# A change to a kernel

A Trainium2 kernel in raw Bass. Each change is traced through the code before it is run; then its result is given, and at the end why.

## The kernel

This version passes the check below. Parts that the changes do not touch are left out, as marked.

~~~python
from contextlib import ExitStack
import numpy as np
import concourse.bass as bass
from concourse import mybir
F32 = mybir.dt.float32
I32 = mybir.dt.int32
U32 = mybir.dt.uint32
BF16 = mybir.dt.bfloat16
I16 = mybir.dt.int16
U16 = mybir.dt.uint16
ALU = mybir.AluOpType
ACT = mybir.ActivationFunctionType
# ... lines 13 to 17 left out
P = 125
T = N // P
# ... lines 20 to 26 left out
REAL = -(-E // CH)
HEADS = 4
# ... lines 29 to 34 left out
VB = 4
# ... lines 36 to 45 left out
        self.nc, self.a, self.out, self.phase = nc, a, out, 0
    def row(self, name):
        return self.a[name].rearrange("(o d) -> o d", o=1)
def round_up(a, b):
    return -(-a // b) * b
VT = round_up(REAL + T - 1, VB)
# ... lines 52 to 57 stand in the diff
def tiles_of_batch(engine, tile_of_visit, k, tiles):
    return [engine.value_load(tile_of_visit[0:1, ds(k * VB + i, 1)], min_val=0, max_val=tiles - 1) for i in range(VB)]
RING = 8
KEPT_RING = 4
def early_gathers(env, pool):
    for k in range(KEPT_RING):
# ... lines 64 to 68 left out
class Gather:
    def __init__(self, env, ph, batches):
        self.env, self.batches = env, batches
# ... lines 72 to 76 left out
        for s in range(KEPT_RING):
            env.gathered_base[s] += 16 * VB * len(range(s, batches, KEPT_RING))
    def gpsimd(self, pool):
        for k in range(KEPT_RING, self.batches):
# ... lines 81 to 84 left out
    def sync(self, sp):
        for k in range(self.batches):
            self.wait(sp, k)
            sp.dma_start(self.env.v_kept[k], self.rows[:, k % KEPT_RING, :, D:2 * D]).then_inc(self.kept[k % KEPT_RING], 16)
        for s in range(KEPT_RING):
            sp.wait_ge(self.kept[s], 16 * len(range(s, self.batches, KEPT_RING)))
# ... lines 91 to 94 left out
        self.env = env
# ... lines 96 to 110 left out
def sb(env, stack, name, shape, dt=F32):
    return stack.enter_context(env.nc.sbuf_tensor(f"{name}_{env.phase}", shape, dt))
def ps(env, stack, name, shape, dt=F32):
    return stack.enter_context(env.nc.psum_tensor(f"{name}_{env.phase}", shape, dt))
class Visits:
    def __init__(self, env, st, name, width, count, per_quad, keyed):
# ... lines 117 to 120 left out
        self.tile = sb(env, st, f"{name}_tile", [1, self.visits], I32)
        self.slot = sb(env, st, f"{name}_slot", [1, self.visits], I32)
        self.upto = sb(env, st, f"{name}_upto", [1, self.visits], I32)
        self.need = sb(env, st, f"{name}_need", [1, QUADS, per_quad], I32)
def setup_phase(env, a):
    nc = env.nc
    ph = Phase(env)
    with ExitStack() as st:
        rows_i = sb(env, st, "rows_i", [QUADS, 4, CHUNKS, CH], I32)
        rows_f = sb(env, st, "rows_f", [QUADS, 4, CHUNKS, CH])
        unit_max = {n: sb(env, st, f"unit_max{n}", [QUADS, n]) for n in (4, 2)}
        unit_id = {n: sb(env, st, f"unit_id{n}", [QUADS, n]) for n in (4, 2)}
        iota_i = sb(env, st, "iota_i", [128, VT_PAD], I32)
        part_i = sb(env, st, "part_i", [128, 1], I32)
# ... lines 135 to 140 stand in the diff
        key = sb(env, st, "key", [128, 4])
        cmp = [sb(env, st, f"cmp{j}", [128, -(-c // 128), v]) for j, (_, _, c, v, _) in enumerate(passes)]
        tile_bc = [sb(env, st, f"tile_bc{j}", [128, v]) for j, (_, _, _, v, _) in enumerate(passes)]
        unit_bc = [sb(env, st, f"unit_bc{j}", [128, v]) for j, (_, _, _, v, _) in enumerate(passes)]
        sel = [sb(env, st, f"sel{j}", [QUADS, n, v]) for j, (n, _, _, v, _) in enumerate(passes)]
        behind = sb(env, st, "behind", [QUADS, 2])
        wide_i = sb(env, st, "wide_i", [128, BX], I32)
# ... lines 148 to 151 left out
        block_src = sb(env, st, "block_src", [128, BV, BCHUNKS], I32)
        block_part = sb(env, st, "block_part", [128, BV, BCHUNKS], I32)
# ... lines 154 to 158 left out
        bank = [ps(env, st, f"bank{j}", [128, 512]) for j in range(8)]
# ... lines 160 to 166 left out
        with nc.Block() as block:
# ... lines 168 to 187 left out
            def _(pool):
# ... lines 189 to 192 left out
                pool.iota(iota_i[:], [[1, VT_PAD]], base=0, channel_multiplier=0).then_inc(made, 1)
                pool.iota(part_i[:], [[0, 1]], base=0, channel_multiplier=1).then_inc(made, 1)
                pool.memset(env.ones[:], 1.0).then_inc(made, 1)
                pool.memset(env.ident[:], 0.0).then_inc(made, 1)
                pool.iota(wide_i[:], [[1, BX]], base=0, channel_multiplier=0).then_inc(made, 1)
# ... lines 198 to 201 left out
            def _(v):
                n_step = [0]
                def done(ins):
                    n_step[0] += 1
                    ins.then_inc(step, 1)
                    v.wait_ge(step, n_step[0])
                v.wait_ge(made, 6)
                done(v.tensor_copy(env.iota[:], iota_i[:]))
# ... lines 210 to 212 left out
                for n in (4, 2):
                    for c in range(n):
                        done(v.tensor_scalar(unit_id[n][:, c:c + 1], part, float(n), float(c), ALU.mult, ALU.add))
                for j, (n, width, count, visits, out) in enumerate(passes):
                    done(v.tensor_scalar(edges_t[j][:], env.iota[0:QUADS, 0:count], float(width), None, ALU.mult))
                done(v.tensor_scalar(fours[:], env.iota[0:QUADS, 0:32], 4.0, 4.0, ALU.mult, ALU.add))
# ... lines 219 to 228 left out
                for j, (n, width, count, visits, out) in enumerate(passes):
                    ins = v.tensor_tensor(ahead[j][:], edges_t[j][:].unsqueeze(1).to_broadcast([QUADS, n, count]),
                                          unit_max[n][:].unsqueeze(2).to_broadcast([QUADS, n, count]), ALU.is_gt)
# ... lines 232 to 235 left out
                for j, (n, width, count, visits, out) in enumerate(passes):
                    for s, (w0, m) in enumerate(sets[j]):
                        at = key_col[j] + s
                        done(v.tensor_scalar(key[0:m, at:at + 1], bank[0][0:m, at:at + 1], env.part[0:m, :], float(w0),
                                             ALU.add, ALU.add))
                        ins = v.tensor_scalar(cmp[j][0:m, s, :], env.iota[0:m, 0:visits], key[0:m, at:at + 1], None, ALU.is_ge)
                    ins.then_inc(compared, 1)
                done(v.tensor_reduce(behind[:], ahead[2][:], AX.X, ALU.add))
                done(v.scalar_tensor_tensor(out=behind[:], in0=behind[:], scalar=-1.0, in1=unit_id[2][:], op0=ALU.mult, op1=ALU.add))
                done(v.tensor_scalar(behind[:], behind[:], float(NW), None, ALU.add))
# ... lines 246 to 251 stand in the diff
                    ins.then_inc(selected, 1)
                    if out is not None:
                        done(v.tensor_copy(out[0:1, 0:visits], tile_bc[j][0:1, :]))
                done(v.tensor_scalar(env.pairs.upto[:], unit_bc[2][0:1, :], 1.0, None, ALU.add))
                v.wait_ge(chunk_values, 1)
                done(v.scalar_tensor_tensor(out=env.rel_dst[:], in0=tile_bc[0][:], scalar=float(-P), in1=bank[4][:, 0:VT_PAD],
# ... lines 258 to 262 left out
                for c in range(2):
                    done(v.scalar_tensor_tensor(out=rel_w[:, :, c], in0=tile_bc[2][:], scalar=float(-WN), in1=bank[1 + c][:, 0:nv],
                                                op0=ALU.mult, op1=ALU.add))
                done(v.tensor_scalar(in_a[:], rel_w[:], 0.0, None, ALU.is_ge))
                done(v.scalar_tensor_tensor(out=in_b[:], in0=rel_w[:], scalar=float(WN), in1=in_a[:], op0=ALU.is_lt, op1=ALU.mult))
                for c in range(2):
                    done(v.scalar_tensor_tensor(out=in_a[:, :, c], in0=bank[(3, 0)[c]][:, 0:nv], scalar=float(WN),
# ... lines 270 to 277 left out
                done(v.tensor_copy(env.pairs.slot[:], bank[7][0:1, 0:env.pairs.visits]))
# ... lines 279 to 281 left out
                done(v.tensor_tensor(block_same[:, 1:BV], tile_bc[1][:, 1:BV], tile_bc[1][:, 0:BV - 1], ALU.is_equal))
# ... lines 283 to 290 left out
                for c in range(BCHUNKS):
                    done(v.scalar_tensor_tensor(out=block_key[:, :, c], in0=tile_bc[1][:], scalar=float(-BW), in1=bank[1 + c][:, 0:BV],
                                                op0=ALU.mult, op1=ALU.add))
                done(v.tensor_scalar(block_in[:], block_key[:], 0.0, None, ALU.is_ge))
                done(v.scalar_tensor_tensor(out=block_in[:], in0=block_key[:], scalar=float(BW), in1=block_in[:], op0=ALU.is_lt,
                                            op1=ALU.mult))
                done(v.scalar_tensor_tensor(out=block_high[:], in0=block_high[:], scalar=float(BW), in1=block_key[:], op0=ALU.mult,
# ... lines 298 to 345 left out
def stats_phase(env, x, mean=None, rstd=None):
# ... lines 347 to 349 left out
    with ExitStack() as st:
# ... lines 351 to 354 left out
        summed, whole, rooted, step = ph.sem(), ph.sem(), ph.sem(), ph.sem()
        with nc.Block() as block:
# ... lines 357 to 363 left out
            def _(v):
                with v.Fori(0, T) as t:
                    v.bn_stats(moments[:, ds(t, 1), :], x[:, ds(t, 1), :]).then_inc(summed, 1)
                v.wait_ge(summed, T)
# ... lines 368 to 493 left out
def project_phase(env, w, bias, cols, kind, out_table=None):
    nc = env.nc
    ph = Phase(env)
    banks = -(-cols // 512)
    with ExitStack() as st:
# ... lines 499 to 512 left out
        with nc.Block() as block:
# ... lines 514 to 533 left out
            def _(v):
# ... lines 535 to 538 left out
                with v.Fori(0, G) as g:
# ... lines 540 to 546 left out
                    for i in range(GT):
                        t = g * GT + i
                        v.wait_ge(multiplied, t + 1 + GT)
                        for b in range(banks):
                            s = slice(b * 512, min(cols, b * 512 + 512))
                            here = prod[0:P, i % 2, b, 0:s.stop - s.start]
# ... lines 553 to 591 left out
            def _(act):
# ... lines 593 to 595 left out
                with act.Fori(0, G) as g:
                    for i in range(GT):
# ... lines 598 to 605 left out
                        else:
                            act.activation(x_t[:, i].rearrange("p k n -> p (k n)"), turned[:, i % 2, 0:K2 * P],
                                           ACT.Copy).then_inc(x_t_ready, 1)
def make_hits(v, env, out, key_of_edge, width, k):
    return v.tensor_tensor(out, env.iota[:, 0:width].unsqueeze(1).to_broadcast([128, VB, width]),
                           key_of_edge[:, ds(k * VB, VB)].unsqueeze(2).to_broadcast([128, VB, width]), ALU.is_equal)
def score_phase(env):
    nc = env.nc
    ph = Phase(env)
    batches = VT // VB
    with ExitStack() as st:
# ... lines 617 to 619 left out
        hit = sb(env, st, "hit", [128, SLOTS, VB, 128])
# ... lines 621 to 630 left out
        hits_made, turned, turned_copied, multiplied, q_copied, summed, scored = [ph.sem() for _ in range(7)]
        with nc.Block() as block:
# ... lines 633 to 641 left out
            def _(v):
# ... lines 643 to 646 left out
                def hits(k, slot):
                    make_hits(v, env, hit[:, slot], env.rel_dst, 128, k)
                    make_hits(v, env, hit_type[:, slot], env.type64, R64, k).then_inc(hits_made, 1)
                hits(0, 0)
                hits(1, 1)
                def one_batch(k, slot, lap):
# ... lines 653 to 658 left out
                    v.tensor_tensor(terms[:].rearrange("p v (h d) -> p v h d", h=HEADS), k_rows,
                                    rel.unsqueeze(2).to_broadcast([128, VB, HEADS, HD]), ALU.add).then_inc(gather.freed, 1)
                    v.wait_ge(gather.freed, k + 1)
                    v.wait_ge(q_copied, k + (1 + SLOTS))
                    v.tensor_tensor(terms[:], terms[:], q_rows[:, slot], ALU.mult).then_inc(summed, 1)
                    v.wait_ge(summed, k + 1)
# ... lines 665 to 669 left out
            def _(pe):
                pe.wait_ge(rel_scaled, 1)
                def turn(k, slot):
                    pe.wait_ge(hits_made, k + 1)
# ... lines 674 to 693 left out
            def _(act):
                act.sem_inc(turned_copied, 1)
                act.sem_inc(q_copied, SLOTS)
                def copy(k, slot):
# ... lines 698 to 701 left out
                    act.activation(type_t[:, slot], ps_type[0:R64, :], ACT.Copy).then_inc(turned_copied, 1)
                copy(0, 0)
                def one_batch(k, slot, lap):
# ... lines 705 to 708 left out
                    act.activation(q_rows[:, slot], ps_q[:, slot % 2], ACT.Copy).then_inc(q_copied, 1)
# ... lines 710 to 713 left out
def weights_phase(env):
# ... lines 715 to 719 left out
    with ExitStack() as st:
# ... lines 721 to 739 left out
        def of_runs(ap):
            return ap[:, 0:VT, :].rearrange("p (r i) h -> p i h r", i=SPAN)
        with nc.Block() as block:
# ... lines 743 to 771 left out
            def _(act):
                act.activation(score_runs[:], of_runs(env.scores), ACT.Copy).then_inc(in_runs, 1)
                for g, (lo, n) in enumerate(groups):
                    act.wait_ge(turned, g + 1)
                    act.activation(score[:, lo * 128:(lo + n) * 128], score_ps[:, g, 0:n * 128], ACT.Copy).then_inc(score_out, 1)
# ... lines 777 to 781 left out
            def _(v):
                n_step = [0]
                def done(ins):
                    n_step[0] += 1
                    ins.then_inc(step, 1)
                    v.wait_ge(step, n_step[0])
                v.tensor_copy(key_runs[:], env.rel_dst[:, 0:VT].rearrange("p (r i) -> p i r", i=SPAN).unsqueeze(2).to_broadcast(
# ... lines 789 to 796 left out
                done(v.tensor_tensor(gap[:, 1:length], key[:, 1:length], key[:, 0:length - 1], ALU.is_equal))
# ... lines 798 to 812 left out
                done(v.tensor_tensor(runs[:, :, 1:RUNS], first.rearrange("p (h r) -> p h r", h=HEADS)[:, :, 1:RUNS],
                                     last.rearrange("p (h r) -> p h r", h=HEADS)[:, :, 0:RUNS - 1], ALU.is_equal))
# ... lines 815 to 834 left out
VC = D + HEADS + 1
def attend_phase(env):
    nc = env.nc
    ph = Phase(env)
    batches = VT // VB
    deep = 8
    with ExitStack() as st:
        rows = sb(env, st, "v_rows", [128, deep, VB, D])
        hit = sb(env, st, "hit", [128, SLOTS, VB, 128])
# ... lines 844 to 850 stand in the diff
        with nc.Block() as block:
            @block.sync
            def _(sp):
                ph.clear_other()
                for k in range(batches):
                    if k >= deep:
                        sp.wait_ge(weighed, k - deep + 1)
                    sp.dma_start(rows[:, k % deep], env.v_kept[k]).then_inc(landed[k % deep], 16)
                    if k % SLOTS == 0 and deep < k <= deep + SLOTS * G:
                        g = (k - deep) // SLOTS - 1
                        sp.dma_start(env.rows[:, g * GT:(g + 1) * GT, :], env.kv_table[g * GN:(g + 1) * GN, D:2 * D].rearrange(
                            "(t p) d -> p t d", p=P)).then_inc(own_landed, 16)
                sp.wait_ge(own_landed, 16 * G)
# ... lines 864 to 870 stand in the diff
                    if k >= SLOTS:
                        pool.wait_ge(multiplied, k - SLOTS + 1)
                    pool.tensor_tensor(summand[:, slot, :, 0:D].rearrange("p v (h d) -> p v h d", h=HEADS),
                                       rows[:, k % deep].rearrange("p v (h d) -> p v h d", h=HEADS),
                                       env.scores[:, k * VB:(k + 1) * VB, :].unsqueeze(3).to_broadcast([128, VB, HEADS, HD]),
# ... lines 876 to 911 stand in the diff
                    act.activation(summand[:, k % SLOTS, :, D:D + HEADS], env.scores[:, k * VB:(k + 1) * VB, :], ACT.Copy).then_inc(copied, 1)
            @block.tensor
            def _(pe):
                for k in range(batches):
                    slot = k % SLOTS
# ... lines 917 to 926 stand in the diff
    def __init__(self, unit):
        self.unit, self.tiles = unit, unit // 128
        self.units = round_up((2 * N + 8 * (unit - 1)) // unit, 4)
        self.most = -(-N // unit)
        self.rows = self.units * unit
        self.parts = self.rows // 128
CUTS = {"L0": Cut(256), "L1": Cut(128)}
class Route:
    def __init__(self, env, st, ph, count_ps, cut):
        self.env, self.count_ps, self.cut, ne = env, count_ps, cut, 8
# ... lines 937 to 939 left out
        self.part_of_slot = sb(env, st, "part_of_slot", [P, 2, 2, T], I32)
# ... lines 941 to 945 left out
        self.both = sb(env, st, "both", [P, T, ne])
        self.earlier = sb(env, st, "earlier", [P, P])
# ... lines 948 to 954 left out
        self.slot = sb(env, st, "slot", [P, 2, T])
# ... lines 956 to 959 left out
        env, cols = self.env, T * self.ne
# ... lines 961 to 972 left out
    def vector(self, v, done, one_a, one_b, top, top2):
        env, ne = self.env, self.ne
        v.tensor_copy(env.gate_of_choice[:, 0, :], top[:])
        v.tensor_copy(env.gate_of_choice[:, 1, :], top2[:])
        done(v.tensor_scalar(self.earlier[:], env.iota[0:P, 0:P], env.part[0:P, :], None, ALU.is_gt))
# ... lines 978 to 993 left out
        done(v.tensor_scalar(self.limit[:], env.iota[0:P, 0:self.cut.most], float(self.cut.unit), None, ALU.mult))
        done(v.tensor_tensor(self.over[:], self.limit[:].unsqueeze(1).to_broadcast([P, ne, self.cut.most]),
                             total.unsqueeze(2).to_broadcast([P, ne, self.cut.most]), ALU.is_lt))
# ... lines 997 to 1005 left out
        done(v.tensor_tensor(self.ended[:], end[0:1, :].unsqueeze(1).to_broadcast([1, self.cut.units, ne]),
                             env.iota[0:1, 0:self.cut.units].unsqueeze(2).to_broadcast([1, self.cut.units, ne]), ALU.is_le))
        done(v.tensor_reduce(self.expert[:], self.ended[:], AX.X, ALU.add))
        done(v.tensor_scalar(self.expert[:], self.expert[:], float(ne - 1), None, ALU.min))
        done(v.tensor_copy(env.expert_of_unit[:, 0:self.cut.units], self.expert[:]))
        done(v.tensor_tensor(self.units[:], end[:], self.units[:], ALU.subtract))
        done(v.tensor_scalar(self.units[:], self.units[:], float(self.cut.unit), None, ALU.mult))
        done(v.tensor_tensor(self.in_tile[:], upto[:], self.in_tile[:], ALU.subtract))
        done(v.tensor_tensor(self.inside[:], self.inside[:], self.in_tile[:], ALU.add))
        done(v.tensor_tensor(self.inside[:], self.inside[:], self.units[:].unsqueeze(1).to_broadcast([P, T, ne]), ALU.add))
        for c, one in enumerate((one_a, one_b)):
            done(v.tensor_tensor(self.both[:], self.inside[:], one[:], ALU.mult))
            done(v.tensor_reduce(self.slot[:, c, :], self.both[:], AX.X, ALU.add))
        done(v.memset(env.slots[:], 0))
        done(v.tensor_copy(env.slots[0:P], self.slot[:]))
# ... lines 1021 to 1023 left out
        done(v.tensor_copy(self.tile[:], env.iota[0:P, 0:T]))
        for c in range(2):
            v.tensor_tensor(self.lo_hot[:, c], self.part_f[:, 1, c, :].unsqueeze(2).to_broadcast([P, T, 128]),
                            env.iota[0:P, 0:128].unsqueeze(1).to_broadcast([P, T, 128]), ALU.is_equal).then_inc(self.lo_made, 1)
            done(v.tensor_tensor(self.hi_hot[:], self.part_f[:, 0, c, :].unsqueeze(2).to_broadcast([P, T, self.cut.parts]),
                                 env.iota[0:P, 0:self.cut.parts].unsqueeze(1).to_broadcast([P, T, self.cut.parts]), ALU.is_equal))
# ... lines 1030 to 1036 left out
        done(v.scalar_tensor_tensor(out=env.token_of_slot[:, 0:self.cut.parts], in0=tile, scalar=float(P), in1=self.row[:], op0=ALU.mult,
                                    op1=ALU.add))
class TwoOfEight:
    def __init__(self, env, st, ph, count_ps, cut):
        self.env = env
# ... lines 1042 to 1049 left out
    def vector(self, v, logit_ps, bias, least):
        n = [0]
        def done(ins):
            n[0] += 1
            ins.then_inc(self.step, 1)
            v.wait_ge(self.step, n[0])
# ... lines 1056 to 1058 left out
        here = logit_ps[0:P, 0:T * 8].rearrange("p (t e) -> p t e", t=T)
# ... lines 1060 to 1077 left out
        done(v.scalar_tensor_tensor(out=probs[:], in0=self.one_a[:], scalar=-2.0, in1=probs[:], op0=ALU.mult, op1=ALU.add))
# ... lines 1079 to 1088 left out
class Moments:
    def __init__(self, env, st, ph, name):
# ... lines 1091 to 1094 left out
        self.summed, self.joined, self.rooted, self.inverted = [ph.sem() for _ in range(4)]
    def sum_up(self, v, g, ready, rows_of):
        for t in group(g):
            v.wait_ge(ready, t + 1)
            v.bn_stats(self.moments[:, t, :], rows_of(t)).then_inc(self.summed, 1)
        for t in group(g):
            v.wait_ge(self.summed, t + 1)
# ... lines 1102 to 1112 left out
def message_router_phase(env):
# ... lines 1114 to 1116 left out
    with ExitStack() as st:
# ... lines 1118 to 1143 left out
        with nc.Block() as block:
# ... lines 1145 to 1170 left out
            def _(v):
# ... lines 1172 to 1182 left out
                def messages(g):
                    for t in group(g):
                        if t >= 2 * GT:
                            v.wait_ge(turned, t - 2 * GT + 1)
                        v.tensor_tensor(msg[:, t % (2 * GT), :].rearrange("p (h d) -> p h d", h=HEADS),
                                        env.sums[:, t, 0:D].rearrange("p (h d) -> p h d", h=HEADS),
                                        rden[:, t, :].unsqueeze(2).to_broadcast([P, HEADS, HD]), ALU.mult).then_inc(scaled, 1)
# ... lines 1190 to 1199 left out
                def gains(g):
# ... lines 1201 to 1203 left out
                    for t in group(g):
                        here = env.sums[:, t, 0:D]
                        v.scalar_tensor_tensor(out=here, in0=here, scalar=first.mv[:, t, 0:1], in1=gamma[:], op0=ALU.subtract,
                                               op1=ALU.mult).then_inc(gained, 1)
                    for t in group(g):
                        here = env.sums[:, t, 0:D]
# ... lines 1210 to 1285 left out
            def _(act):
# ... lines 1287 to 1289 left out
                def messages(g):
                    for t in group(g):
# ... lines 1292 to 1294 left out
                        act.activation(msg_t[:, t % 3, :], turned_ps[:, t % 2, 0:K2 * P], ACT.Copy).then_inc(turned_out, 1)
                def route(g):
                    for t in group(g):
# ... lines 1298 to 1300 left out
                        act.activation(a_t[:, t % 3, :], again_ps[:, t % 2, 0:K2 * P], ACT.Copy).then_inc(again_out, 1)
# ... lines 1302 to 1312 left out
def relation_router_phase(env):
# ... lines 1314 to 1316 left out
    with ExitStack() as st:
# ... lines 1318 to 1325 left out
        before = sb(env, st, "before", [P, 2 * GT, D])
# ... lines 1327 to 1342 left out
        with nc.Block() as block:
# ... lines 1344 to 1476 left out
            def _(act):
                act.wait_ge(prepared, 1)
                act.wait_ge(w_landed, 96)
                def copy_turned(t):
# ... lines 1481 to 1483 left out
                    act.activation(o_t[:, t % 3, :], turn_ps[:, t % 2, 0:K2 * P], ACT.Copy).then_inc(turned_out, 1)
# ... lines 1485 to 1499 left out
                def route(g):
                    for t in group(g):
# ... lines 1502 to 1504 left out
                        act.activation(a_t[:, t % 3, :], again_ps[:, 0:K2 * P], ACT.Copy).then_inc(again_out, 1)
# ... lines 1506 to 1515 left out
def routed_experts_phase(env, kind):
# ... lines 1517 to 1523 left out
    with ExitStack() as st:
# ... lines 1525 to 1558 left out
        with nc.Block() as block:
            @block.sync
            def _(sp):
# ... lines 1562 to 1580 left out
                with sp.Fori(0, cut.units // n_slots - 1) as it:
                    for s in range(n_slots):
                        j = it * n_slots + s
                        sp.wait_ge(copied, j * cut.tiles + (cut.tiles + cut.tiles))
                        load_weights(j + n_slots, s)
                        store(j, s)
                for s in range(n_slots):
                    sp.wait_ge(copied, (cut.units - n_slots + s) * cut.tiles + 2 * cut.tiles)
# ... lines 1589 to 1603 left out
            def _(pool):
                pool.memset(eps[:], 1e-5).then_inc(prepared, 1)
                for j in range(cut.units):
                    if kind == "L1" and j == 3 * n_slots:
                        pool.wait_ge(next_landed, 32)
                        pool.tensor_tensor(shift[:], bias_bc[:].unsqueeze(1).to_broadcast([P, T, D]),
                                           env.norm2[:].unsqueeze(2).to_broadcast([P, T, D]), ALU.mult).then_inc(shift_made, 1)
                    if j >= n_slots:
                        pool.wait_ge(turned, j - n_slots + 1)
                    for c in range(cut.tiles):
                        pool.indirect_dma_start(rows[:, j % n_slots, c, :], None, env.token_table, bass.IndirectOffsetOnAxis(
                            env.token_of_slot[:, j * cut.tiles + c:j * cut.tiles + c + 1], 0)).then_inc(env.gathered[j % n_slots], 16)
# ... lines 1616 to 1624 left out
            def _(pe):
                pe.sem_inc(finished, n_slots)
                pe.sem_inc(copied, cut.tiles)
                def turn(j, s, lap):
                    pe.wait_ge(env.gathered[s], first_gather[s] + 16 * cut.tiles * (lap + 1))
# ... lines 1630 to 1645 left out
                def output(j, s):
                    pe.wait_ge(activated, j * hc + (hc + 4))
                    for c in range(cut.tiles):
                        pe.wait_ge(copied, j * cut.tiles + (c + 1))
# ... lines 1650 to 1663 left out
                def project(t):
                    here = hidden_ps[0:P, 2 + t % 2, 0:D]
# ... lines 1666 to 1685 left out
            def _(act):
# ... lines 1687 to 1697 left out
                def hidden_values(j, s):
                    act.wait_ge(landed[s], (j // n_slots + 1) * (16 * loads))
                    act.wait_ge(finished, j * cut.tiles + (n_slots - cut.tiles))
# ... lines 1701 to 1711 left out
                def finish(g):
                    for t in group(g):
# ... lines 1714 to 1719 left out
                        else:
# ... lines 1721 to 1723 left out
                            act.activation(x_t[:, t % 3, :], hidden_ps[:, t % 2, 0:K2 * P], ACT.Copy).then_inc(next_turned_out, 1)
# ... lines 1725 to 1733 left out
            def _(v):
                def copy_out(j, s, lap):
                    v.wait_ge(stored[s], lap * 16 + 1)
                    v.wait_ge(landed[s], lap * (16 * loads) + 16 * loads)
                    for c in range(cut.tiles):
                        v.wait_ge(finished, j * cut.tiles + (c + 1 + n_slots))
# ... lines 1740 to 1780 left out
def wide_tail_phase(env):
# ... lines 1782 to 1787 left out
    with ExitStack() as st:
# ... lines 1789 to 1814 left out
        prepared, updated, summed, aggregated, rooted, inverted = [ph.sem() for _ in range(6)]
# ... lines 1816 to 1826 left out
        with nc.Block() as block:
# ... lines 1828 to 1848 left out
            def _(v):
# ... lines 1850 to 1852 left out
                def moment(t, again):
                    v.bn_stats(moments[:, again, t, :], env.x[:, t, :]).then_inc(summed, 1)
                    v.wait_ge(summed, again * T + t + 1)
# ... lines 1856 to 1868 left out
                def done(ins):
                    n_chain[0] += 1
                    ins.then_inc(chain, 1)
                    v.wait_ge(chain, n_chain[0])
# ... lines 1873 to 2065 left out
            def _(act):
# ... lines 2067 to 2070 left out
                def copy_turned(g, i, again):
# ... lines 2072 to 2074 left out
                    act.activation(x_t[:, :, t * P:(t + 1) * P], turn_ps[:, use % 2, 0:K2 * P].rearrange("p (k n) -> p k n", k=K2),
                                   ACT.Copy).then_inc(turned_out, 1)
                def copy_gate(g, i):
                    use = first_gate[g] + i
                    act.wait_ge(turned, use + 1)
                    act.activation(gate_t[:, g * GT + i, :], turn_ps[0:ne, use % 2, 0:P], ACT.Copy).then_inc(turned_out, 1)
# ... lines 2081 to 2129 left out
        self.env, self.table, self.over, self.multiplied = env, table, over, multiplied
# ... lines 2131 to 2153 left out
class Blocks:
    HOT, SUMS = 2, 3
    def __init__(self, env, st, ph):
        self.env = env
# ... lines 2158 to 2164 left out
        self.ps = ps(env, st, "block_ps", [128, 2, 2, 512])
        self.landed, self.hot, self.counted, self.summed = [ph.sem() for _ in range(4)]
        self.stored = [ph.sem() for _ in range(self.SUMS)]
    def sync(self, sp):
        env = self.env
# ... lines 2170 to 2181 left out
    def count(self, pe, k):
        s = k % self.HOT
        pe.wait_ge(self.hot, k + 1)
        if k >= 2:
            pe.wait_ge(self.summed, k - 1)
# ... lines 2187 to 2191 left out
    def add_up(self, v, k):
# ... lines 2193 to 2196 left out
        if k > 0:
            v.wait_ge(self.summed, k)
        v.scalar_tensor_tensor(out=self.sums[:, s, :].rearrange("p (two n) -> p two n", two=2),
                               in0=self.sums[:, (k - 1) % self.SUMS, :].rearrange("p (two n) -> p two n", two=2), scalar=self.same[:, k:k + 1],
                               in1=self.ps[:, k % 2, :, 0:BHALF], op0=ALU.mult, op1=ALU.add).then_inc(self.summed, 1)
    def store(self, act, k):
        s = k % self.SUMS
        act.wait_ge(self.summed, k + 1)
# ... lines 2205 to 2208 left out
def window_sum_phase(env, table):
# ... lines 2210 to 2212 left out
    lead, banks = 3, 4
# ... lines 2214 to 2218 left out
    with ExitStack() as st:
# ... lines 2220 to 2222 left out
        hit = sb(env, st, "hit", [128, lead + 1, step * chunks, rows])
        sum_ps = ps(env, st, "sum_ps", [128, banks, 512])
        cleared, hits_made, summed = [ph.sem() for _ in range(3)]
        assert visits % step == 0
        with nc.Block() as block:
# ... lines 2228 to 2236 left out
            def _(act):
                act.activation(sums[0:rows, half:over.count, :], env.ones[0:rows, 0:1].unsqueeze(2).to_broadcast(
                    [rows, over.count - half, D]), ACT.Copy, scale=0.0).then_inc(cleared, 1)
# ... lines 2240 to 2243 left out
            def _(v):
                def make_hits(g):
                    v.tensor_tensor(hit[:, g % (lead + 1)], env.iota[:, 0:rows].unsqueeze(1).to_broadcast([128, step * chunks, rows]),
                                    over.key[:, g * step:(g + 1) * step, :].rearrange("p v c -> p (v c)").unsqueeze(2).to_broadcast(
                                        [128, step * chunks, rows]), ALU.is_equal).then_inc(hits_made, 1)
                def add(g):
                    tiles = [v.value_load(over.tile[0:1, g * step + i:g * step + i + 1], min_val=0, max_val=over.count - 1)
                             for i in range(step)]
                    for i in range(step):
                        k = g * step + i
                        v.wait_ge(multiplied, k + 1)
                        if k > 0:
                            v.wait_ge(summed, k)
                        here = sums[0:rows, ds(tiles[i], 1), :].rearrange("p o c -> p (o c)")
                        v.tensor_tensor(here, here, sum_ps[0:rows, k % banks, 0:D], ALU.add).then_inc(summed, 1)
                for g in range(lead):
                    make_hits(g)
                v.memset(sums[0:rows, 0:half, :], 0.0).then_inc(cleared, 1)
                v.memset(blocks.sums[:], 0).then_inc(cleared, 1)
                v.wait_ge(cleared, 3)
# ... lines 2264 to 2276 left out
            def _(pe):
                for g in range(groups):
# ... lines 2279 to 2284 left out
                    pe.wait_ge(hits_made, g + 1)
                    pe.wait_ge(gather.rows_ready, upto)
                    for i in range(step):
                        k = g * step + i
                        if k >= banks:
                            pe.wait_ge(summed, k - banks + 1)
# ... lines 2291 to 2295 left out
def dense_sum_phase(env, table, sums, onto):
# ... lines 2297 to 2299 left out
    raws, floats, banks = 2 * per_tile, 2, 8
    whole = N // 128
    with ExitStack() as st:
# ... lines 2303 to 2310 left out
        with nc.Block() as block:
# ... lines 2312 to 2327 left out
            def _(v):
                def take(t):
                    v.wait_ge(multiplied, t + 1)
                    here = sums[0:P, t, :]
                    v.tensor_tensor(here, here, sum_ps[0:P, t % banks, 0:D], ALU.add).then_inc(taken, 1)
# ... lines 2333 to 2346 left out
            def _(pe):
                for t in range(T):
                    pe.wait_ge(converted, (t + 1) * per_tile)
                    if t >= banks:
                        pe.wait_ge(taken, t - banks + 1)
# ... lines 2352 to 2359 left out
            def _(act):
                if not onto:
                    for t in range(T):
                        act.wait_ge(multiplied, t + 1)
                        act.activation(sums[0:P, t, :], sum_ps[0:P, t % banks, 0:D], ACT.Copy).then_inc(taken, 1)
# ... lines 2365 to 2450 left out
def relation_attention_phase(env):
# ... lines 2452 to 2461 left out
    with ExitStack() as st:
# ... lines 2463 to 2481 left out
        landed, cleared, placed = ph.sem(), ph.sem(), ph.sem()
# ... lines 2483 to 2485 left out
        topped, lowered, exped, summed, inverted, chosen = [ph.sem() for _ in range(6)]
# ... lines 2487 to 2489 left out
        def slot(g, j):
            return (g if g < KEPT else g - KEPT) * SW + j
        with nc.Block() as block:
            @block.sync
            def _(sp):
                ph.clear_other()
                sp.wait_ge(cleared, 1)
# ... lines 2497 to 2513 left out
            def _(pool):
                pool.memset(place[:], 0.0).then_inc(cleared, 1)
# ... lines 2516 to 2593 left out
            def _(act):
# ... lines 2595 to 2618 left out
                def copy_weights(g):
# ... lines 2620 to 2622 left out
                    act.activation(weight[:].rearrange("p (s h u) -> p s h u", s=R6, h=2),
                                   weight_ps[0:WR, 0:HEADS * R6].rearrange("p (u h s) -> p s h u", u=2, h=2), ACT.Copy).then_inc(weights_out, 1)
# ... lines 2625 to 2643 left out
            def _(v):
# ... lines 2645 to 2648 left out
                def take_own(g, p):
# ... lines 2650 to 2655 left out
                    v.tensor_tensor(own[0:WR, :, 0:q, :], score_ps[0:WR, :, 0:q * WN].rearrange("p u (q n) -> p u q n", n=WN),
                                    mine[:].unsqueeze(1).unsqueeze(1).to_broadcast([WR, 2, q, WN]), ALU.mult).then_inc(masked, 1)
# ... lines 2658 to 2662 left out
                def choose(g):
# ... lines 2664 to 2668 left out
                    v.tensor_reduce(total[:], score[0:WR], AX.X, ALU.add).then_inc(summed, 1)
                    v.wait_ge(summed, g + 1)
# ... lines 2671 to 2702 left out
def small_tail_phase(env):
# ... lines 2704 to 2711 left out
    with ExitStack() as st:
# ... lines 2713 to 2747 left out
        prepared, scaled, bent, updated, summed, aggregated = [ph.sem() for _ in range(6)]
# ... lines 2749 to 2765 left out
        def tile_of(g, i):
            return g * GT + i
        with nc.Block() as block:
# ... lines 2769 to 2796 left out
            def _(v):
# ... lines 2798 to 2803 left out
                def moment(t):
                    v.wait_ge(updated, t + 1)
                    v.bn_stats(moments[:, t, :], env.x[:, t, :]).then_inc(summed, 1)
                    v.wait_ge(summed, t + 1)
# ... lines 2808 to 2820 left out
                def done(ins):
                    n_chain[0] += 1
                    ins.then_inc(chain, 1)
                    v.wait_ge(chain, n_chain[0])
# ... lines 2825 to 2832 left out
                def choose(g):
                    v.wait_ge(logits_made, (g + 1) * GT)
                    here = logit_ps[0:P, g * GT * ne:(g + 1) * GT * ne].rearrange("p (t e) -> p t e", t=GT)
# ... lines 2836 to 2968 left out
            def _(act):
# ... lines 2970 to 2973 left out
                def copy_turned(t):
                    act.wait_ge(turned, t + 1)
                    act.activation(x_t[:, :, t * P:(t + 1) * P], turn_ps[:, t % 2, 0:K2 * P].rearrange("p (k n) -> p k n", k=K2),
                                   ACT.Copy).then_inc(turned_out, 1)
# ... lines 2978 to 2983 left out
                def between(n, spot):
# ... lines 2985 to 2987 left out
                    if k == 2 and g + 1 < G:
                        copy_turned(tile_of(g + 1, spot))
# ... lines 2990 to 3023 left out
def routing_buffers(env, st, ring):
    env.gates = sb(env, st, "gates", [P, T, 8])
    rows_all = sb(env, st, "rows_all", [128, 2 * KEPT_RING * VB if ring else T, D])
    env.rows = rows_all[0:P, 0:T, :]
    if ring:
        env.ring = rows_all[:].rearrange("p (s v two) d -> p s v (two d)", v=VB, two=2)
    env.gate_of_choice = sb(env, st, "gate_of_choice", [P, 2, T])
    env.slots = sb(env, st, "slots", [128, 2, T], I32)
    env.expert_of_unit = sb(env, st, "expert_of_unit", [1, max(c.units for c in CUTS.values())], I32)
    env.token_of_slot = sb(env, st, "token_of_slot", [128, max(c.parts for c in CUTS.values())], I32)
def build(nc, a, out):
    env = Env(nc, a, out)
    with ExitStack() as st:
        env.sem_sets = [[st.enter_context(nc.semaphore(f"set{s}_{i}")) for i in range(48)] for s in range(2)]
        env.gathered = [st.enter_context(nc.semaphore(f"gathered_{s}")) for s in range(RING)]
        env.gathered_base = [0] * RING
        env.mean = sb(env, st, "mean", [P, T])
        env.rstd = sb(env, st, "rstd", [P, T])
        env.norm2 = sb(env, st, "norm2", [P, T])
        env.norm3 = sb(env, st, "norm3", [P, T])
        env.ident = sb(env, st, "ident", [128, 128])
        env.ones = sb(env, st, "ones", [128, 128])
        env.iota = sb(env, st, "iota", [128, VT_PAD])
        env.part = sb(env, st, "part", [128, 1])
        env.pairs = Visits(env, st, "pairs", WN, NW, 2, True)
        env.src_of_chunk = sb(env, st, "src_of_chunk", [128, QUADS, CHUNKS], I32)
        env.block_last = sb(env, st, "block_last", [1, BC], I32)
        env.block_wide = nc.dram_tensor("block_wide", (128, BX), I16).ap()
        env.block_key = nc.dram_tensor("block_key", (128, BV, BCHUNKS), F32).ap()
        env.block_low = nc.dram_tensor("block_low", (128, BV, BCHUNKS), F32).ap()
        env.block_same = nc.dram_tensor("block_same", (128, BV), F32).ap()
        env.blocks = nc.dram_tensor("blocks", (BV, 128, BX), U16).ap()
        env.k_table = nc.dram_tensor("k_table", (N, D), F32).ap()
        env.kv_table = nc.dram_tensor("kv_table", (N, 2 * D), F32).ap()
        env.v_kept = nc.dram_tensor("v_kept", (VT // VB, 128, VB, D), F32).ap()
        env.x_kept = nc.dram_tensor("x_kept", (P, T, D), F32).ap()
        env.o_table = nc.dram_tensor("o_table", (NS * SW * WN, D), F32).ap()
        env.windows_kept = nc.dram_tensor("windows_kept", (WR, MOVED, D), F32).ap()
        env.token_table = nc.dram_tensor("token_table", (N, D), F32).ap()
# ... lines 3063 to 3068 stand in the diff
        env.x = sb(env, x_stack, "x", [P, T, D])
        setup_phase(env, a)
        f0 = ExitStack()
        routing_buffers(env, f0, True)
        with ExitStack() as l0:
            env.scores = sb(env, l0, "scores", [128, VT_PAD, HEADS])
# ... lines 3075 to 3079 left out
            env.sums = sb(env, l0, "sums", [P, T, VC])
# ... lines 3081 to 3084 left out
        x_stack.close()
# ... lines 3086 to 3091 left out
        env.x = sb(env, x_stack, "x", [P, T, D])
# ... lines 3093 to 3102 left out
        x_stack.close()
# ... lines 3104 to 3133 left out
~~~

## The check

Each version is built for the chip and then run in the instruction-level simulator with its race detector on. The run must end, and the outputs must be finite and agree with the reference within bounds. A version can fail by a data race, a semaphore race, a deadlock, NaN or inf, wrong values, a read of memory that it has not written, or a refusal by the build. The simulator fills memory that was never written with NaN and refuses most reads of bytes that still belong to an earlier tile.

## Change 1, to the kernel above

~~~diff
--- before.py
+++ after.py
@@ -52,6 +52,7 @@
 AHEAD = 3
 VT_PAD = round_up(VT + AHEAD * VB, 2)
 SLOTS = 4
+WORD = 32
 def batch_loop(engine, total, head, block):
     for k in range(total):
         block(k, k % SLOTS, k // SLOTS)
@@ -135,6 +136,7 @@
         fours = sb(env, st, "fours", [QUADS, 32])
         passed = sb(env, st, "passed", [QUADS, 32])
         ring_row = sb(env, st, "ring_row", [QUADS, 2])
+        batch_word = sb(env, st, "batch_word", [1, VT // VB])
         passes = [(4, P, T, VT_PAD, env.tile_of_visit), (CHUNKS // BCHUNKS, BW, BC, BV, None), (2, WN, NW, env.pairs.visits, env.pairs.tile)]
         edges_t = [sb(env, st, f"edges_t{j}", [QUADS, c]) for j, (_, _, c, _, _) in enumerate(passes)]
         ahead = [sb(env, st, f"ahead{j}", [QUADS, n, c]) for j, (n, _, c, _, _) in enumerate(passes)]
@@ -246,6 +248,13 @@
                 for j, (n, width, count, visits, out) in enumerate(passes):
                     v.wait_ge(tiled, j + 1)
                     done(v.tensor_scalar(tile_bc[j][:], bank[1 + j][:, 0:visits], -1.0, None, ALU.add))
+                    if j == 0:
+                        of_batch = tile_bc[j][0:1, 0:VT].rearrange("p (k i) -> p i k", i=VB)
+                        done(v.tensor_copy(batch_word[:], of_batch[:, VB - 1, :]))
+                        for i in reversed(range(VB - 1)):
+                            done(v.scalar_tensor_tensor(out=batch_word[:], in0=batch_word[:], scalar=float(WORD), in1=of_batch[:, i, :],
+                                                        op0=ALU.mult, op1=ALU.add))
+                        done(v.tensor_copy(env.tiles_of_batch[:], batch_word[:]))
                     done(v.tensor_tensor(unit_bc[j][:], env.iota[:, 0:visits], tile_bc[j][:], ALU.subtract))
                     for c in range(n):
                         ins = v.tensor_scalar(sel[j][:, c, :], unit_bc[j][0:QUADS, :], unit_id[n][:, c:c + 1], None, ALU.is_equal)
@@ -844,7 +853,9 @@
         summand = sb(env, st, "summand", [128, SLOTS, VB, VC])
         odd_sums = sb(env, st, "odd_sums", [P, T, VC])
         sum_of = [env.sums, odd_sums]
-        ps_sum = ps(env, st, "ps_sum", [128, 2, VB, 512])
+        banks = 7
+        ps_sum = ps(env, st, "ps_sum", [128, banks, 512])
+        columns = ps(env, st, "columns", [128, 512])[:, 0:128]
         cleared, hits_made, multiplied, summed, weighed, copied = [ph.sem() for _ in range(6)]
         own_landed = ph.sem()
         landed = [ph.sem() for _ in range(deep)]
@@ -864,7 +875,7 @@
             @block.gpsimd
             def _(pool):
                 pool.memset(summand[:], 1.0).then_inc(cleared, 1)
-                pool.wait_ge(cleared, 3)
+                pool.wait_ge(cleared, 4)
                 for k in range(batches):
                     slot = k % SLOTS
                     pool.wait_ge(landed[k % deep], 16 * (k // deep + 1))
@@ -876,36 +887,36 @@
                                        ALU.mult).then_inc(weighed, 1)
             @block.vector
             def _(v):
-                def tile_of(k, i):
-                    return v.value_load(env.tile_of_visit[0:1, k * VB + i:k * VB + i + 1], min_val=0, max_val=T - 1)
+                def tiles_of(k):
+                    word = v.value_load(env.tiles_of_batch[0:1, k:k + 1], min_val=0, max_val=WORD ** VB - 1)
+                    return [((word >> (5 * i)) & (WORD - 1)).with_bounds(min_val=0, max_val=T - 1) for i in range(VB)]
                 def add(k, tiles):
-                    following = []
                     for i in range(VB):
                         if k * VB + i >= 2:
                             v.wait_ge(summed, k * VB + i - 1)
                         here = sum_of[i % 2][:, ds(tiles[i], 1), :].rearrange("p o c -> p (o c)")
-                        v.tensor_tensor(here, here, ps_sum[0:P, k % 2, i, 0:VC], ALU.add).then_inc(summed, 1)
-                        if k + 1 < batches:
-                            following.append(tile_of(k + 1, i))
-                    return following
+                        v.tensor_tensor(here, here, ps_sum[0:P, (k * VB + i) % banks, 0:VC], ALU.add).then_inc(summed, 1)
                 def hits(k):
-                    make_hits(v, env, hit[:, k % SLOTS], env.rel_dst, 128, k).then_inc(hits_made, 1)
+                    v.tensor_tensor(hit[:, k % SLOTS], columns.unsqueeze(1).to_broadcast([128, VB, 128]),
+                                    env.rel_dst[:, k * VB:(k + 1) * VB].unsqueeze(2).to_broadcast([128, VB, 128]),
+                                    ALU.is_equal).then_inc(hits_made, 1)
                 v.memset(env.sums[:], 0.0).then_inc(cleared, 1)
                 v.memset(odd_sums[:], 0.0).then_inc(cleared, 1)
-                v.wait_ge(cleared, 3)
+                v.wait_ge(cleared, 4)
                 for k in range(SLOTS):
                     hits(k)
-                tiles = [tile_of(0, i) for i in range(VB)]
                 for k in range(batches):
+                    tiles = tiles_of(k)
                     v.wait_ge(multiplied, k + 1)
                     if k + SLOTS < batches:
                         hits(k + SLOTS)
-                    tiles = add(k, tiles)
+                    add(k, tiles)
                 v.wait_ge(summed, batches * VB)
                 v.tensor_tensor(env.sums[:], env.sums[:], odd_sums[:], ALU.add)
             @block.scalar
             def _(act):
-                act.wait_ge(cleared, 3)
+                act.activation(columns, env.iota[:, 0:128], ACT.Copy).then_inc(cleared, 1)
+                act.wait_ge(cleared, 4)
                 for k in range(batches):
                     if k >= SLOTS:
                         act.wait_ge(multiplied, k - SLOTS + 1)
@@ -917,10 +928,11 @@
                     pe.wait_ge(hits_made, k + 1)
                     pe.wait_ge(weighed, k + 1)
                     pe.wait_ge(copied, k + 1)
-                    if k >= 2:
-                        pe.wait_ge(summed, (k - 1) * VB)
                     for i in range(VB):
-                        mm = pe.matmul(ps_sum[0:P, k % 2, i, 0:VC], hit[:, slot, i, 0:P], summand[:, slot, i, :],
+                        n = k * VB + i
+                        if n >= banks:
+                            pe.wait_ge(summed, n - banks + 1)
+                        mm = pe.matmul(ps_sum[0:P, n % banks, 0:VC], hit[:, slot, i, 0:P], summand[:, slot, i, :],
                                        start=True, stop=True)
                     mm.then_inc(multiplied, 1)
 class Cut:
@@ -3063,6 +3075,7 @@
         env.y_slots = nc.dram_tensor("y_slots", (max(c.rows for c in CUTS.values()), D), F32).ap()
         x_stack = ExitStack()
         env.tile_of_visit = sb(env, x_stack, "tile_of_visit", [1, VT_PAD], I32)
+        env.tiles_of_batch = sb(env, x_stack, "tiles_of_batch", [1, VT // VB], I32)
         env.src_of_visit = sb(env, x_stack, "src_of_visit", [128, VT_PAD], I32)
         env.rel_dst = sb(env, x_stack, "rel_dst", [128, VT_PAD])
         env.type64 = sb(env, x_stack, "type64", [128, VT_PAD])
~~~

### Trace

1. Hunks in order.
 - `WORD = 32`: a new constant.
 - `batch_word` [1, VT // VB] fp32: new SBUF in the setup phase.
 - Setup vector code, at j == 0: packs four tile numbers per batch and copies the result to `env.tiles_of_batch`.
 - Attend PSUM: `ps_sum` goes from [128, 2, VB, 512] to [128, 7, 512]; new `columns`, one bank.
 - Gpsimd: `cleared` threshold goes from 3 to 4.
 - Vector: one load per batch with shift and mask; banks are `(k * VB + i) % banks`; hits read `columns` from PSUM; threshold 4.
 - Scalar: writes `columns`, increments `cleared`, waits for 4.
 - Tensor: the wait on `summed` moves inside the matmul loop.
 - Build: `env.tiles_of_batch` [1, VT // VB] I32 in `x_stack`.

2. Packing arithmetic. `of_batch = tile_bc[j][0:1, 0:VT].rearrange("p (k i) -> p i k", i=VB)`, and VT is rounded up to VB, so the split is even. `of_batch[:, VB - 1, :]` is a [1, VT // VB] view of step 4, the shape of `batch_word`. The word starts as t3; then i = 2, 1, 0 each give word * 32 + t_i. The result is t0 + 32 t1 + 1024 t2 + 32768 t3. The reader takes `(word >> (5 * i)) & (WORD - 1)`, which gives t_i. The order agrees.

3. Does a tile number fit in five bits? T = N // 125 and N is not printed. `rows_all` in the ring case has `2 * KEPT_RING * VB` = 32 entries in its middle dimension, and `env.rows = rows_all[0:P, 0:T, :]` needs T <= 32. So tiles are at most 31. The largest word is 32^4 - 1 = 1048575, below 2^24, so the Vector engine's fp32 arithmetic, which the Trainium skill's VectorE page calls exact for integers below 2^24, loses nothing. The lower bound: the same `tile_bc[0]` row is copied to `env.tile_of_visit`, whose loads already had min_val 0 for all VT visits.

4. Same-engine ordering in the packing. Each instruction reads what the preceding one wrote: `tile_bc`, `batch_word` four times, then the integer copy. A read-after-write on VectorE needs a semaphore. Each is wrapped in `done`, which increments `step` and waits for `n_step[0]`. The in-place `scalar_tensor_tensor` has the same start address and shape for in0 and out. All operands are in partition 0 of SBUF, so no quadrants differ. The waits of other engines visible here use `tiled`, `selected` and `compared`, not counts of `step`; any hidden user of `step` is in left-out lines.

5. Lifetime of `env.tiles_of_batch`. It is entered in `x_stack` before `setup_phase(env, a)`, beside `tile_of_visit`. `x_stack.close()` follows the `l0` block that holds scores and sums. Setup writes all VT // VB words; attend reads `k` from 0 to VT // VB - 1. No unwritten word is read, and the phases are separate blocks. The growth is two rows of VT // VB words, a few hundred bytes at most under any plausible VT; the full SBUF total cannot be formed.

6. PSUM space. Before: 2 * 4 = 8 banks. After: 7 + 1 = 8 banks. Each entry of 512 fp32 is exactly one 2 KiB bank, and VC columns lie within one bank. `columns` is a [128, 128] view of bank eight.

7. `columns` as an operand. ScalarE writes fp32 to PSUM from SBUF `env.iota`, which is legal for a 4-byte dtype. The hits instruction has one PSUM tensor input (`columns`) and one SBUF input (`rel_dst`); the Trainium skill's PSUM page permits at most one tensor input from PSUM for VectorE, so this is within it. `columns.unsqueeze(1).to_broadcast([128, VB, 128])` has the output's shape and the values 0..127 that `env.iota[:, 0:width]` supplied. `VT_PAD` must exceed 128 columns already, since `make_hits` used 128.

8. Who orders the write of `columns` before its first read? Four increments of `cleared` exist: pool memset of `summand`, two vector memsets, the activation. Every printed wait is for 4, which needs all of them. Vector calls `hits(0)` only after `v.wait_ge(cleared, 4)`. The activation's own increment precedes the scalar wait, as do the pool and vector increments before theirs, so there is no cycle. After this ScalarE writes only `summand`, in SBUF, so no second engine touches the `columns` bank while VectorE reads it.

9. Bank reuse between PE and vector. Matmul n writes bank n % 7 and for n >= 7 waits `summed >= n - 6`.
 - n = 7 (k = 1, i = 3): bank 0, waits for 1, which is add 0, the reader of bank 0.
 - n = 8 (k = 2, i = 0): bank 1, waits for 2, add 1.
 - n = 41: bank 6, waits for 35, adds 0..34; the last user was 34, also bank 6.
 Could a later add's increment stand in for an earlier one? Adds run on VectorE's strict FIFO, and add n itself waits for `summed >= n - 1`. Before add 36 could start, `summed` must be 35, so only adds 34 and 35 may be unfinished at once; with FIFO, 35 increments mean adds 0..34. A PE write to n % 7 never meets an outstanding read of that bank.

10. Vector's read after the matmul. `v.wait_ge(multiplied, k + 1)` is raised by the last matmul of batch k, and matmuls complete in program order, so all four banks are filled. During batch k's adds, PE may write batch k+1: n up to 4k + 7, each gated by step 9, so the banks are disjoint from those still being read.

11. Did the removed wait `pe.wait_ge(summed, (k - 1) * VB)` protect anything else? It protected only the PSUM half. `hit` and `summand` reuse is gated by `multiplied` on vector, pool and scalar: `hits(k + SLOTS)` runs after `multiplied >= k + 1`.

12. Deadlock question, now that PE waits mid-batch. Batch k's last matmul waits for `summed >= 4k - 3`, add 4k - 4, the first of batch k-1. That add needs `multiplied >= k`, raised by batch k-1's end, and `hits(k + 3)`, which needs no PE progress in batch k. At k = 1 it needs `summed >= 1`: batch 0's first add after `multiplied >= 1`. The last batch has the same form. No cycle.

13. Sums. Visit parity still selects `env.sums` or `odd_sums`; add n waits for n - 2 on the same buffer, and the final `tensor_tensor` waits for `batches * VB`. `tiles = tiles_of(k)` now precedes use in the same trip, and the old lookahead's end test goes with the lookahead.

14. Register expressions. `word >> (5 * i)`, `&` and `.with_bounds` rely on builder methods not defined here. Bass lowers expressions to register operations; the bound 0..T-1 matches the data. Whether these methods or the register count are refused is not decided by printed lines.

15. Weighing. No race, wait mismatch or wrong index was found. The riskiest new access is the seven-bank rotation, closed by `pe.wait_ge(summed, n - banks + 1)`; the remaining doubt is the builder's handling of the shift-and-mask expressions. The forecast is a pass.

Verdict before the run: it passes the check (chance of passing: 87 in 100).

### Result

The version passed the check. It also gave the right result on a Trainium2 chip.

## Why change 1 passed

A near version failed with a data race:

~~~text
PsumBankConflict: PSUM bank conflict (core 0): PE WRITE(ps_sum_5) and the earlier DVE READ(ps_sum_5) both use PSUM bank 0, partitions 0-31, and nothing orders them: the earlier instruction is DVE instruction #794 and engine PE is only synchronized with DVE instructions through #791.
Prior Instruction I-13913 : DVE TensorTensor out=[dt.float32@hit_5_set+1536:[[2048, 128], [1, 512]]] in=[dt.float32@ps_sum_5_set+384:[[4096, 128], [0, 4], [1, 128]], dt.float32@rel_dst_0_set+12:[[428, 128], [1, 4], [0, 128]]] op=AluOpType.is_equal  update:S[set0_1]++1
[cut]
~~~

From that version to this one:

~~~diff
--- before.py
+++ after.py
@@ -854,6 +854,7 @@
         odd_sums = sb(env, st, "odd_sums", [P, T, VC])
         sum_of = [env.sums, odd_sums]
-        ps_sum = ps(env, st, "ps_sum", [128, 2, VB, 512])
-        columns = ps_sum[:, 0, 0, 512 - 128:512]
+        banks = 7
+        ps_sum = ps(env, st, "ps_sum", [128, banks, 512])
+        columns = ps(env, st, "columns", [128, 512])[:, 0:128]
         cleared, hits_made, multiplied, summed, weighed, copied = [ph.sem() for _ in range(6)]
         own_landed = ph.sem()
@@ -895,5 +896,5 @@
                             v.wait_ge(summed, k * VB + i - 1)
                         here = sum_of[i % 2][:, ds(tiles[i], 1), :].rearrange("p o c -> p (o c)")
-                        v.tensor_tensor(here, here, ps_sum[0:P, k % 2, i, 0:VC], ALU.add).then_inc(summed, 1)
+                        v.tensor_tensor(here, here, ps_sum[0:P, (k * VB + i) % banks, 0:VC], ALU.add).then_inc(summed, 1)
                 def hits(k):
                     v.tensor_tensor(hit[:, k % SLOTS], columns.unsqueeze(1).to_broadcast([128, VB, 128]),
@@ -928,8 +929,9 @@
                     pe.wait_ge(weighed, k + 1)
                     pe.wait_ge(copied, k + 1)
-                    if k >= 2:
-                        pe.wait_ge(summed, (k - 1) * VB)
                     for i in range(VB):
-                        mm = pe.matmul(ps_sum[0:P, k % 2, i, 0:VC], hit[:, slot, i, 0:P], summand[:, slot, i, :],
+                        n = k * VB + i
+                        if n >= banks:
+                            pe.wait_ge(summed, n - banks + 1)
+                        mm = pe.matmul(ps_sum[0:P, n % banks, 0:VC], hit[:, slot, i, 0:P], summand[:, slot, i, :],
                                        start=True, stop=True)
                     mm.then_inc(multiplied, 1)
~~~

The most exposed place is the PSUM bank that VectorE reads for every `hits(k)`. Here `columns = ps(env, st, "columns", [128, 512])[:, 0:128]` gives it a bank of its own, and `n % banks` with `banks = 7` never reaches that bank.

The near version had `columns = ps_sum[:, 0, 0, 512 - 128:512]`, the tail of the bank that PE writes at `k % 2 == 0, i == 0`. Its message fits: DVE #794 reads `ps_sum_5_set+384` with `rel_dst_0_set+12` and writes `hit_5_set+1536`, so it is `hits(3)`. Counting back, `hits(0)` is #791, exactly what `pe.wait_ge(hits_made, k + 1)` requires at k = 0. The PE write is therefore likely the first matmul, started while `hits(1)` to `hits(3)` may still be reading. Disjoint columns do not help: the PSUM page's rule, and the message's, is bank by 32-partition quadrant.

Giving up one bank leaves seven, so the two-halves scheme goes. `pe.wait_ge(summed, n - banks + 1)` then keeps each rewrite behind the add that read that bank: n = 7 waits for 1.

The trace in hindsight. The forecast was right. Steps 6 to 9 decided it: a separate eighth bank, one PSUM input, four increments of `cleared`, and the seven-bank wait.

Step 10 is false in "PE may write batch k+1: n up to 4k + 7". Hits run ahead by `SLOTS`, and n = 4k + 8 and 4k + 9 wait only for `summed` 4k + 2 and 4k + 3, so PE can be in batch k+2 while add 4k + 3 is pending. n = 4k + 10 needs 4k + 4. Step 9's gate covers these, so the finding stands.

Step 14 left open whether the builder takes the shift, mask and `with_bounds`; the pass settles that. Step 4 left hidden users of `step` to left-out lines. Its "waits of other engines visible here" is inaccurate: the printed `tiled` wait is VectorE's own, and `selected` and `compared` appear only as VectorE's increments; the other engines' waits in that phase are themselves left out.

To carry over. When a constant is moved into PSUM for VectorE to read, check that no matmul writes any column of that bank and quadrant without a wait on those reads. If this takes a bank from a rotation, recompute each rewrite's wait against the last reader of that bank.
